# A change to a kernel

A Trainium2 kernel in raw Bass. Each change is traced through the code before it is run; then its result is given, and at the end why.

## The inputs

From the reference program:

~~~python
kernel_name = 'mk_gnn_resnorm_d1_gnn_r8_8547be'
_drawn_inputs = setup_inputs
def setup_inputs(seed: int=0):
    np.random.seed(seed)
    _w = jnp.asarray
    def _rec_inputs():
        import jax
        import jax.numpy as jnp
        _gk = jax.random.key(seed)
        x = -0.0001006 + 1 * jax.random.normal(jax.random.fold_in(_gk, 1), (12500, 96), jnp.float32)
        _s = jax.random.randint(jax.random.fold_in(_gk, 2), (200000,), 0, 12500, jnp.int32)
        _d = jax.random.randint(jax.random.fold_in(_gk, 3), (200000,), 0, 12500, jnp.int32)
        _loop = jnp.arange(12500, dtype=jnp.int32)
        src = jnp.concatenate([_s, _d, _loop])
        dst = jnp.concatenate([_d, _s, _loop])
        _o = jnp.argsort(dst, stable=True)
        src = src[_o]
        dst = dst[_o]
        edge_attr_96 = 5.93493e-05 + 1.00006 * jax.random.normal(jax.random.fold_in(_gk, 11), (412500, 96), jnp.float32)
        return (x, src, dst, edge_attr_96)
    x, src, dst, edge_attr_96 = _rec_inputs()
    def _L0_gnn_setup():
        import jax, jax.numpy as jnp
        import numpy as np
        N_NODES = 6250
        N_EDGES = 100000
        IN_DIM = 96
        NUM_HEADS = 8
        HEAD_DIM = IN_DIM // NUM_HEADS
        key = jax.random.key(seed)
        ks = jax.random.split(key, 11)
        s = 1.0 / np.sqrt(IN_DIM)
        return {'x': jax.random.normal(ks[0], (N_NODES, IN_DIM), dtype=jnp.float32), 'edge_index': jax.random.randint(ks[1], (2, N_EDGES), 0, N_NODES, dtype=jnp.int64), 'edge_attr': jax.random.normal(ks[2], (N_EDGES, IN_DIM), dtype=jnp.float32), 'Wq': jax.random.normal(ks[3], (IN_DIM, IN_DIM), dtype=jnp.float32) * s, 'bq': jax.random.normal(ks[4], (IN_DIM,), dtype=jnp.float32) * s, 'Wk': jax.random.normal(ks[5], (IN_DIM, IN_DIM), dtype=jnp.float32) * s, 'bk': jax.random.normal(ks[6], (IN_DIM,), dtype=jnp.float32) * s, 'We': jax.random.normal(ks[7], (IN_DIM, IN_DIM), dtype=jnp.float32) * s, 'be': jax.random.normal(ks[8], (IN_DIM,), dtype=jnp.float32) * s, 'Wv': jax.random.normal(ks[9], (IN_DIM, IN_DIM), dtype=jnp.float32) * s, 'bv': jax.random.normal(ks[10], (IN_DIM,), dtype=jnp.float32) * s}
    _L0_gnn_all = _L0_gnn_setup()
    _L0_gnn_in = {k: v for k, v in _L0_gnn_all.items() if k in ('Wq', 'bq', 'Wk', 'bk', 'We', 'be', 'Wv', 'bv')}
    del _L0_gnn_all
    return {'x': x, 'src': src, 'dst': dst, 'edge_attr_96': edge_attr_96, 'L0_gnn_Wq': _L0_gnn_in['Wq'], 'L0_gnn_bq': _L0_gnn_in['bq'], 'L0_gnn_Wk': _L0_gnn_in['Wk'], 'L0_gnn_bk': _L0_gnn_in['bk'], 'L0_gnn_We': _L0_gnn_in['We'], 'L0_gnn_be': _L0_gnn_in['be'], 'L0_gnn_Wv': _L0_gnn_in['Wv'], 'L0_gnn_bv': _L0_gnn_in['bv']}
def setup_inputs(seed=0):
    import zlib
    import numpy as np
    out = dict(_drawn_inputs(seed))
    spreads = {}
    factors = {}
    for name, (base, spread) in spreads.items():
        noise = np.random.default_rng([zlib.crc32(name.encode()), seed]).standard_normal(out[name].shape)
        drawn = base * np.exp(spread * noise) if base else spread * noise
        out[name] = jnp.asarray(drawn.astype(out[name].dtype))
    for name, factor in factors.items():
        out[name] = (out[name] * factor).astype(out[name].dtype)
    return out
~~~

## The kernel

This version passes the check below. Parts that the changes do not touch are left out, as marked.

~~~python
from contextlib import ExitStack
import concourse.bass as bass
from concourse import mybir
ALU = mybir.AluOpType
ACT = mybir.ActivationFunctionType
AX_X = mybir.AxisListType.X
F32 = mybir.dt.float32
BF16 = mybir.dt.bfloat16
I32 = mybir.dt.int32
I16 = mybir.dt.int16
U8 = mybir.dt.uint8
P = 128
HEADS = 8
G = 4
CHUNK = P * G
WIN = 32
WIN_SHIFT = 5
PARTS = 3
SUM_LAG = 5
DEPTH = 4
TURN_LEAD = 3
COPY_LEAD = 2
Q_DEPTH = 2
# ... lines 24 to 27 left out
SEL = WIN * PARTS
# ... lines 29 to 36 left out
BASES = 8
# ... lines 38 to 45 left out
LAST = 2
# ... lines 47 to 58 left out
NP = 125
NP16 = 112
BATCH = 4
NOWHERE = -20000
FAR = 255
def at_least(engine, sem, value):
    if not (isinstance(value, int) and value <= 0):
        engine.wait_ge(sem, value)
# ... lines 67 to 76 left out
def run_batches(engine, step, batches, lag, shift=0, unroll=4, ahead=0):
    rounds = (batches - 1 - shift - ahead) // unroll
    for b in range(unroll + shift):
        step(b, b % unroll)
    with engine.Fori(1, rounds) as i:
        for u in range(unroll):
            step(i * unroll + u + shift, (u + shift) % unroll)
    for b in range(rounds * unroll + shift, batches + lag):
        step(b, b % unroll)
def gnn_kernel(nc, x, src, dst, edge_attr, Wq, bq, Wk, bk, We, be, Wv, bv, out):
    N, D = x.shape
# ... lines 88 to 90 left out
    DZ = D + HEADS
    C = (E + CHUNK - 1) // CHUNK
# ... lines 93 to 96 left out
    TILES = N // NP
    N_PAD = (N + WIN + P - 1) // P * P
# ... lines 99 to 101 left out
    assert NQ * NJ == FULL and FULL == C - 1 and NP * TILES == N
    BATCHES = TILES // BATCH
    NODES = NP * BATCH
    EARLY = BATCHES - LAST
    assert EARLY + OUT_LAG <= C // BLOCK
    assert TILES % BATCH == 0 and BATCHES % 4 == 1 and 1 << WIN_SHIFT == WIN
    assert N_PAD < 1 << 15 and SEL <= P
    assert G * D + 2 * WIN + G * HEADS <= 512  and DUP % G == 0 and BATCH * max(DZ, NP) <= 512 and NQ * G <= 512 and BATCH % 2 == 0
    kv_dram = nc.dram_tensor("kv_table", (N, 2 * D), F32)
# ... lines 111 to 115 left out
    with ExitStack() as ctx:
        def sb(name, shape, dt=F32):
            return ctx.enter_context(nc.sbuf_tensor(name, shape, dt))
        def sem(name):
            return ctx.enter_context(nc.semaphore(name))
# ... lines 121 to 144 left out
        msg_mem = sb("msg_mem", [P, MSG_RING * G * DZ])
        msg = msg_mem[:, :].rearrange("p (c g f) -> p c g f", g=G, f=DZ)
# ... lines 147 to 149 left out
        zero = sb("zero", [P, 1])
        pad_rows = x_res_mem[0:N_PAD - N, P:P + PARTS * D // 2].bitcast(BF16)
        accT = sb("accT", [P, N_PAD])
        xT = accT[0:DA, 0:N]
# ... lines 154 to 176 left out
        eaT = sb("eaT", [DA, DEPTH, CHUNK])
        away = sb("away", [SEL, 2, CHUNK], BF16)
        ohT = sb("ohT", [SEL, MSG_RING, CHUNK], BF16)
        oh = sb("oh", [P, DEPTH, G, WIN])
# ... lines 181 to 190 left out
        mean_var = sb("mean_var", [P, 2, BATCH, 2])
        eps = sb("eps", [P, 1])
        acc_out = sb("acc_out", [P, NP * BATCH])
        x_last = sb("x_last", [P, LAST * BATCH * D])[:, :].rearrange("p (u j d) -> p u j d", j=BATCH, d=D)
# ... lines 195 to 198 left out
        acc_first = sb("acc_first", [P, 1])
        table_warm = sb("table_warm", [P, 1])
        std = sb("std", [P, 2, BATCH])
        std_inv = sb("std_inv", [P, 2, BATCH])
        shift = sb("shift", [P, 2, BATCH])
        bank = [ctx.enter_context(nc.psum_tensor(f"bank{i}", [P, 512], F32)) for i in range(8)]
        e_ps = [bank[i][:, 0:G * D] for i in range(DEPTH)]
        sum_ps = [bank[i][0:DZ, G * D:G * D + WIN] for i in range(DEPTH)]
        weight_ps = [bank[i][:, G * D + WIN:G * D + WIN + G * HEADS] for i in range(DEPTH)]
        column_ps = [bank[i][:, G * D + WIN + G * HEADS:G * D + 2 * WIN + G * HEADS] for i in range(DEPTH)]
        late_ps = bank[DEPTH:2 * DEPTH]
        q_ps = bank[DEPTH:DEPTH + Q_DEPTH]
        turn_ps = bank[DEPTH + Q_DEPTH:DEPTH + Q_DEPTH + TURN_DEPTH]
        def sums_of(s, v):
            if isinstance(s, int) and s > C:
                return late_ps[(s - SUM_LAG) % DEPTH][0:DZ, G * D:G * D + WIN]
            return sum_ps[v]
# ... lines 216 to 261 left out
        acc_zeroed = sem("acc_zeroed")
# ... lines 263 to 275 left out
        pe_step = sem("pe_step")
# ... lines 277 to 287 left out
        acc_added = sem("acc_added")
# ... lines 289 to 306 left out
        f_rel_set = sem("f_rel_set")
        f_oh_built = sem("f_oh_built")
        f_sums_ready = sem("f_sums_ready")
        f_acc_added = sem("f_acc_added")
        f_chunk_done = sem("f_chunk_done")
        f_chunk_done_act = sem("f_chunk_done_act")
        acc_turned = sem("acc_turned")
        x_last_in = [sem(f"x_last_in{i}") for i in range(LAST)]
        z_step = sem("z_step")
        y_attended = sem("y_attended")
        res_added = sem("res_added")
        stats_made = sem("stats_made")
        var_ready = sem("var_ready")
        eps_set = sem("eps_set")
        acc_first_set = sem("acc_first_set")
        rooted = sem("rooted")
        std_inverted = sem("std_inverted")
        mean_negated = sem("mean_negated")
        coef_ready = sem("coef_ready")
        y_ready = sem("y_ready")
        y_stored = [sem(f"y_stored{i}") for i in range(LAST)]
        early_step = sem("early_step")
        early_seen = sem("early_seen")
        x_early_in = sem("x_early_in")
        early_rooted = sem("early_rooted")
        early_stored = sem("early_stored")
        def nodes(table, b, lo, hi):
            return table[bass.ds(b * NODES + lo * BATCH, (hi - lo) * BATCH), :].rearrange("(p j) d -> p j d", j=BATCH)
        def query_nodes(b, lo, hi):
            return q_dram[bass.ds((b * NODES + lo * BATCH) * PARTS, (hi - lo) * (BATCH * PARTS)), :].rearrange(
                "(p j k) d -> p j k d", j=BATCH, k=PARTS)
        NODE_PARTS = [(0, NP16), (NP16, NP)]
        def landed_half(engine, c, u):
            if isinstance(c, int):
                engine.wait_ge(off_b_in[u // HALF], 16 * (c // RING + 1))
# ... lines 342 to 356 left out
        def load_bases(engine, first):
            return nc.values_load_multi_w_load_instructions(
                base_tab[0:1, bass.ds(first, BASES)], engines=(engine.engine,), min_val=0, max_val=N - 1,
                skip_runtime_bounds_check_because=IN_TAB)[1]
        def taken(engine, sem, value=1):
# ... lines 362 to 364 left out
        def further_pass(engine, chunk, every=None, after=None):
            reach = engine.value_load(most[0:1, 0:1], min_val=0, max_val=N)
            with engine.If(reach > 0):
                with engine.Fori(0, C) as c:
                    if every is not None:
                        every(c)
                    extra = engine.value_load(extra_tab[0:1, bass.ds(c, 1)], min_val=0, max_val=N // WIN)
# ... lines 372 to 383 left out
        def within(node):
            return nc.s_assert_within(node, 0, N - 1, skip_runtime_bounds_check_because=
                                      "a chunk's windows end with the one that holds its greatest destination")
        def load_edges(engine, s, g):
# ... lines 388 to 390 left out
            for edge, slot, chunks in parts:
                engine.dma_start(ea[:, slot:slot + chunks, :, :].rearrange("p c g d -> p c (g d)"),
                                 edge_attr[bass.ds(edge, chunks * CHUNK), :].rearrange(
# ... lines 394 to 401 left out
        def load_offsets(engine, s, h):
            count = min(HALF, C - s) if isinstance(s, int) else HALF
            engine.dma_start(off_b[:, h * HALF:h * HALF + count, :], off_dram[bass.ds(s * CHUNK, count * CHUNK)].rearrange(
                "(a c r) -> a c r", a=1, c=count).to_broadcast((SEL_LOAD, count, CHUNK))).then_inc(off_b_in[h], 16)
# ... lines 406 to 411 left out
        def groups_gathered(s, u):
            return G if isinstance(s, int) and s == SP_CHUNK else gathered.get(u, G)
        def load_row_sources(engine, chunk, groups, idx, landed_sem):
            engine.dma_start(idx[:, :].rearrange("a (g p) -> a g p", p=P), src[bass.ds(chunk * CHUNK, CHUNK)].rearrange(
                "(a p g) -> a g p", a=1, g=G)[:, G - groups:G, :], allow_slow_non_contiguous=True).then_inc(landed_sem, 16)
        def load_rows(engine, first, last, idx, rows, landed):
            for p0 in range(first, last, ROW_LOAD):
                count = min(ROW_LOAD, last - p0)
                nodes = nc.values_load_multi_w_load_instructions(
                    idx[0:1, p0:p0 + count], engines=(engine.engine,), min_val=0, max_val=N - 1,
                    skip_runtime_bounds_check_because="sources are numbers of nodes")[1]
                for r, node in zip(range(p0, p0 + count), nodes):
                    engine.dma_start(rows[r % P:r % P + 1, r // P, :].rearrange("a (r d) -> a r d", r=4),
                                     kv_dram[bass.ds(node, 1), :].rearrange("a (r d) -> a r d", r=4)).then_inc(landed[r % len(landed)], 16)
# ... lines 426 to 438 left out
        def _(sp):
# ... lines 440 to 451 left out
            sp.dma_start(base_all[:, :], base_dram.rearrange("(a c) -> a c", a=1).to_broadcast((P, C))).then_inc(tabs_in, 16)
            sp.wait_ge(pad_zeroed, 1)
            sp.dma_start(q_dram[N * PARTS:N_PAD * PARTS, :].rearrange("(n k) d -> n (k d)", k=PARTS), pad_rows).then_inc(pad_stored, 16)
            def load_queries(u, base):
                sp.dma_start(q_win[:, u, :], q_dram[bass.ds(base * PARTS, SEL_READ), :]).then_inc(q_win_in[u // HALF], 16)
# ... lines 457 to 481 left out
            def half_round(s, h, bases, u):
                sp.wait_ge(pe_step, s - HALF)
                sp.sem_inc(loads_allowed, 1)
                t = s + AHEAD
                if not isinstance(s, int) or t < C:
                    load_offsets(sp, t, h)
                    for k in range(min(HALF, C - t) if isinstance(s, int) else HALF):
                        base = sp.value_load(base_tab[0:1, bass.ds(t + k, 1)], min_val=0, max_val=N - 1) if bases is None else bases[k]
# ... lines 490 to 508 left out
            for first in range(0, AHEAD + HALF, BASES):
                first_bases = load_bases(sp, first)
                for k in range(min(BASES, AHEAD + HALF - first)):
# ... lines 512 to 519 left out
            with sp.Fori(4, rounds) as i:
                block_now[:] = [i]
                for g in range(BLOCK // HALF):
                    if g % 2 == 0:
                        bases = load_bases(sp, i * BLOCK + g * HALF + AHEAD)
# ... lines 525 to 531 left out
            def further(c, extra):
                base = sp.value_load(base_tab[0:1, bass.ds(c, 1)], min_val=0, max_val=N - 1)
                first_edge = first_edge_of(c)
                sp.dma_start(ea[:, 0, :, :].rearrange("p g d -> p (g d)"),
                             edge_attr[bass.ds(first_edge, CHUNK), :].rearrange("(p g) d -> p (g d)", g=G)).then_inc(f_ea_in, 16)
                sp.dma_start(f_dst, dst16_dram[bass.ds(c * CHUNK, CHUNK)].rearrange(
                    "(a r) -> a r", a=1).to_broadcast((SEL, CHUNK))).then_inc(f_dst_in, 16)
                sp.dma_start(q_win[0:SEL, 0, :], q_dram[bass.ds(base * PARTS, SEL), :]).then_inc(f_q_win_in, 16)
                with sp.Fori(0, extra) as j:
                    taken(sp, f_load_go)
                    row = within(base + (j + 1) * WIN)
                    sp.dma_start(q_win[0:SEL, 0, :], q_dram[bass.ds(row * PARTS, SEL), :]).then_inc(f_q_win_in, 16)
                taken(sp, f_chunk_done)
            sp.wait_ge(early_step, (EARLY + OUT_LAG) * OUT_STEPS)
            store_early(EARLY - 1)
            for e in range(LAST):
                for lo, hi in NODE_PARTS:
                    sp.dma_start(x_last[lo:hi, e, :, :], nodes(x, EARLY + e, lo, hi)).then_inc(x_last_in[e], 16)
            sp.wait_ge(acc_added, C)
            sp.wait_ge(early_stored, 32 * (EARLY + OUT_LAG))
            def again(b):
                for lo, hi in NODE_PARTS:
                    sp.dma_start(x_early[lo:hi, :, :], nodes(x, b, lo, hi)).then_inc(f_ea_in, 16)
                taken(sp, f_load_go)
                for lo, hi in NODE_PARTS:
                    sp.dma_start(nodes(out, b, lo, hi), y_normed[lo:hi, :, :]).then_inc(f_q_win_in, 16)
# ... lines 558 to 564 stand in the diff
                sp.wait_ge(y_stored[e], 32)
        @block.gpsimd
        def _(pool):
            nc.gpsimd.iota(iota_i, pattern=[[1, P]], base=0, channel_multiplier=0).then_inc(iota_made, 1)
            nc.gpsimd.iota(part_i[:, :], pattern=[[0, 1]], base=0, channel_multiplier=1).then_inc(iota_made, 1)
            pool.wait_ge(iota_made, 2)
            nc.gpsimd.iota(sel_row_i[:, :], pattern=[[0, 1]], base=0,
                           channel_multiplier=(512 + PARTS - 1) // PARTS).then_inc(iota_made, 1)
            nc.gpsimd.iota(limit_tab, pattern=[[1, C]], base=SUM_LAG - STEP_COPY, channel_multiplier=0).then_inc(iota_made, 1)
            pool.wait_ge(iota_made, 4)
            for j in range(NJ):
                for lo, hi in ((0, NP16), (NP16, NQ)):
                    pool.dma_start(dst_nat[lo:hi, j * CHUNK:(j + 1) * CHUNK].bitcast(I32), dst[lo * NJ * CHUNK:hi * NJ * CHUNK].rearrange(
                        "(q j r) -> q j r", q=hi - lo, j=NJ)[:, j, :]).then_inc(dst_in, 16)
# ... lines 579 to 589 left out
            nc.gpsimd.memset(accT[:, N:N_PAD], 0.0).then_inc(acc_zeroed, 1)
            pool.wait_ge(acc_zeroed, 1)
# ... lines 592 to 604 left out
            for j in range(NJ):
                pool.wait_ge(range_step, j + 1)
                nc.gpsimd.tensor_scalar(by_group(off8[:, j * CHUNK:(j + 1) * CHUNK]), by_edge(dst_nat[:, j * CHUNK:(j + 1) * CHUNK]),
                                        lohi[0:NQ, 0, j:j + 1], float(FAR), ALU.subtract, ALU.min).then_inc(off8_made, 1)
            pool.wait_ge(range_step, NJ + 1)
            nc.gpsimd.tensor_scalar(by_group(off8_end), by_edge(dst_end_row), lohi_end[:, 0:1], float(FAR), ALU.subtract, ALU.min).then_inc(off8_made, 1)
# ... lines 611 to 619 left out
            def step(s, u, _):
                slot = u % KV_RING
                room = max(KV_RING // 2, KV_RING - max(0, s - KV_RING) // 6) if isinstance(s, int) else KV_RING // 2
                at_least(pool, msg_ready, s - room + 1)
# ... lines 624 to 627 left out
                    pool.wait_ge(src_copied, s + IDX_GROUP if not isinstance(s, int) else min(s + IDX_GROUP, C))
                pool.sem_inc(slots_taken, 1)
                for g in range(groups_gathered(s, u)):
                    pool.indirect_dma_start(kv[:, slot, g, :], None, kv_dram[:, :],
                                            bass.IndirectOffsetOnAxis(ap=src_idx[:, u % IDX_RING, g:g + 1], axis=0)
                                            ).then_inc(kv_in[slot], 16)
            run_steps(pool, step, C, 0, unroll=BLOCK, first=2)
            def gather(c):
                taken(pool, f_src_in)
                for g in range(G):
                    pool.indirect_dma_start(kv[:, 0, g, :], None, kv_dram[:, :],
                                            bass.IndirectOffsetOnAxis(ap=src_idx[:, 0, g:g + 1], axis=0)
                                            ).then_inc(f_kv_in, 16)
            def further(c, extra):
# ... lines 642 to 661 stand in the diff
            def node_batch(b, u):
                h = u % 2
                if not isinstance(b, int) or b < BATCHES:
                    wait_batch(pe, x_in_landed, b, u)
                    at_least(pe, x_copied, b - 1)
                    for j in range(BATCH):
                        last = nc.tensor.transpose(bank[h][0:D, j * NP:(j + 1) * NP], x_in[0:NP, u, j, :],
                                                   ident[0:NP, 0:NP])
                    last.then_inc(x_turned, 1)
                if not isinstance(b, int) or b >= 1:
                    if isinstance(b, int) and b == 1:
                        pe.wait_ge(w_kvq_in, 16 * 6)
                    m = b - 1
                    pe.wait_ge(x_copied, b)
                    at_least(pe, kv_evac_act, m - 1)
                    at_least(pe, kv_evac_dve, m - 1)
# ... lines 678 to 688 left out
            for b in range(BATCHES + 1):
                node_batch(b, b % 4)
                j = b - TURN_DST
                if 0 <= j < NJ:
                    pe.wait_ge(dst_float, 1)
                    at_least(pe, rel_made, j)
                    turn(j, dst_nat, bank[6], dst_turned)
                elif NJ <= j < 2 * NJ:
# ... lines 697 to 699 left out
            def query_batch(b, u):
                at_least(pe, q_first_off, b - 3)
# ... lines 702 to 715 left out
            pe.wait_ge(columns_made, DEPTH)
            def step(s, u, _):
                n, v, w, t = s - SUM_LAG, u % DEPTH, (u - SUM_LAG) % MSG_RING, s + TURN_LEAD
                projecting = not isinstance(s, int) or 0 <= s < C
                summing = not isinstance(s, int) or n >= 0
                if projecting:
                    pe.wait_ge(ea_turned, s + 1)
                    at_least(pe, kq_done, s - Q_DEPTH + 1)
# ... lines 724 to 733 left out
                elif s >= C:
                    pe.wait_ge(msg_ready, n + 2 if s == C else n + 1)
                if early(s, u) and u in range(STEP_TILE, STEP_TILE + 2 * BATCH, 2) and projecting:
                    if u == STEP_TILE:
                        pe.wait_ge(early_step, early_done(s, u, 1))
                    last = nc.tensor.transpose(q_ps[u % Q_DEPTH][0:NP, G * D:G * D + DZ],
                                               acc_out[0:DZ, :].rearrange("f (p j) -> f j p", j=BATCH)[:, (u - STEP_TILE) // 2, :], ident[0:DZ, 0:DZ])
                if summing:
                    for g in range(G):
                        last = nc.tensor.matmul(sums_of(s, v), msg[:, w, g, :], oh[:, w % DEPTH, g, :],
                                                start=(g == 0), stop=(g == G - 1), skip_group_check=True)
                if projecting or summing:
                    last.then_inc(pe_step, 1)
                if not isinstance(s, int) or t < C:
# ... lines 748 to 750 left out
                    at_least(pe, ea_turned, t - TURN_DEPTH + 1)
# ... lines 752 to 754 left out
            run_steps(pe, step, C, SUM_LAG, lead=TURN_LEAD, unroll=BLOCK, ahead=EA_RING + EA_GROUP, first=4)
# ... lines 756 to 786 left out
            def again(b):
                taken(pe, f_oh_built)
                for j in range(BATCH):
                    last = nc.tensor.transpose(bank[2][0:NP, j * DZ:(j + 1) * DZ],
                                               acc_out[0:DZ, :].rearrange("f (p j) -> f j p", j=BATCH)[:, j, :], ident[0:DZ, 0:DZ])
                last.then_inc(f_sums_ready, 1)
            further_pass(pe, further, None, again)
            pe.wait_ge(acc_added, C)
            acc_cols = accT[0:DZ, EARLY * NODES:N].rearrange("f (b p j) -> f b j p", p=NP, j=BATCH)
            def turn_back(b, u):
                h = u % 2
                at_least(pe, y_attended, b - 1)
                for j in range(BATCH):
                    last = nc.tensor.transpose(bank[h][0:NP, j * DZ:(j + 1) * DZ], acc_cols[:, b, j, :], ident[0:DZ, 0:DZ])
                last.then_inc(acc_turned, 1)
            for b in range(LAST):
                turn_back(b, b % 4)
        @block.scalar
        def _(act):
# ... lines 806 to 809 left out
            def node_batch(b, u):
                h = u % 2
                if not isinstance(b, int) or b < BATCHES:
# ... lines 813 to 815 left out
                    nc.scalar.copy(xT[:, bass.ds(b * (BATCH * NP), BATCH * NP)], bank[h][0:DA, 0:BATCH * NP]).then_inc(x_copied, 1)
# ... lines 817 to 826 left out
            def copy_sources(s, u):
                count = max(0, min(IDX_GROUP, C - s)) if isinstance(s, int) else IDX_GROUP
                if count > 0:
                    nc.scalar.copy(src_idx[:, u:u + count, :], src_tab[:, bass.ds(s * G, count * G)].rearrange(
# ... lines 831 to 855 left out
            def step(s, u, _):
                m, t, w = s - 1, s + DEPTH, (u + DEPTH) % RING
                if not isinstance(s, int) or 0 <= m < C:
                    act.wait_ge(score_ready, m + 1)
                    nc.scalar.activation(msg[:, (u - 1) % MSG_RING, :, D:DZ],
                                         score[:, (u - 1) % 2, :].rearrange("p (g h) -> p g h", g=G), ACT.Exp)
                    nc.scalar.activation(weight_ps[(u - 1) % DEPTH], score[:, (u - 1) % 2, :], ACT.Exp).then_inc(exp_done, 1)
                if not isinstance(s, int) or t < C:
# ... lines 864 to 869 left out
                    if isinstance(s, int) and s == -1:
                        nc.scalar.copy(accT[:, N // 2:N], acc_first[:, 0:1].to_broadcast((P, N - N // 2))).then_inc(acc_zeroed, 1)
                if u % IDX_GROUP == 0 and (not isinstance(s, int) or s > 0):
                    copy_sources(s + IDX_AHEAD, (u + IDX_AHEAD) % IDX_RING)
                if u == STEP_ROOT and early(s, u) and (not isinstance(s, int) or s >= 0):
                    act.wait_ge(early_step, early_done(s, u, 12))
                    nc.scalar.activation(std[0:NP, 0, :], mean_var[0:NP, 0, :, 1], ACT.Sqrt, bias=eps[0:NP, 0:1]).then_inc(early_rooted, 1)
# ... lines 877 to 889 left out
            run_steps(act, step, C, 1, lead=DEPTH, unroll=BLOCK, ahead=IDX_RING + EA_GROUP, first=4)
            def further(c, extra):
# ... lines 892 to 894 left out
                nc.scalar.activation(msg[:, 0, :, D:DZ], score[:, 0, :].rearrange("p (g h) -> p g h", g=G),
                                     ACT.Exp).then_inc(f_exp_done, 1)
                taken(act, f_chunk_done_act)
            def sources(c):
                nc.scalar.copy(src_idx[:, 0, :], src_tab[:, bass.ds(c * G, G)]).then_inc(f_src_in, 1)
                act.wait_ge(f_kv_in, (c + 1) * (16 * G))
            act.wait_ge(most_ready, 1)
            def again(b):
                taken(act, f_score_ready)
                nc.scalar.activation(std[0:NP, 0, :], mean_var[0:NP, 0, :, 1], ACT.Sqrt, bias=eps[0:NP, 0:1]).then_inc(f_exp_done, 1)
            further_pass(act, further, sources, again)
            act.wait_ge(eps_set, 1)
            nc.scalar.activation(table_warm[:, :], eps[:, :], ACT.Sqrt)
            def output(b, u):
                if 1 <= b <= LAST:
                    h = (u - 1) % 2
                    act.wait_ge(var_ready, b)
                    nc.scalar.activation(std[0:NP, h, :], mean_var[0:NP, h, :, 1], ACT.Sqrt, bias=eps[0:NP, 0:1]).then_inc(rooted, 1)
# ... lines 913 to 919 stand in the diff
            for b in range(LAST + 2):
                output(b, b)
        @block.vector
        def _(dve):
            for h in range(2):
                nc.vector.memset(bank[h][D:DA, 0:BATCH * NP], 1.0).then_inc(x_ones_set, 1)
            nc.vector.memset(eps[:, :], EPS_LN).then_inc(eps_set, 1)
            nc.vector.memset(acc_first[0:D, :], 0.0).then_inc(acc_first_set, 1)
            nc.vector.memset(acc_first[D:P, :], 1e-6).then_inc(acc_first_set, 1)
            nc.vector.memset(zero[:, :], 0.0).then_inc(zero_set, 1)
            dve.wait_ge(iota_made, 4)
            nc.vector.tensor_copy(iota[:, :], iota_i).then_inc(ident_step, 1)
            nc.vector.tensor_copy(part[:, :], part_i[:, :]).then_inc(ident_step, 1)
            nc.vector.tensor_scalar(sel_row_i[:, :], sel_row_i[:, :], 9, None, ALU.logical_shift_right).then_inc(ident_step, 1)
            dve.wait_ge(ident_step, 3)
            nc.vector.tensor_copy(sel_row[:, :], sel_row_i[:, :]).then_inc(ident_step, 1)
            nc.vector.tensor_scalar(minus_row[:, :], sel_row_i[:, :], -1.0, None, ALU.mult).then_inc(minus_row_set, 1)
            nc.vector.tensor_tensor(ident[:, :], iota[:, :], part[:, 0:1].to_broadcast((P, P)), ALU.is_equal).then_inc(ident_ready, 1)
# ... lines 938 to 941 left out
            nc.vector.tensor_scalar(limit_tab, limit_tab, OUT_LAG - 1, NODES, ALU.subtract, ALU.mult).then_inc(limits_made, 1)
            dve.wait_ge(w_kvq_in, 16 * 6)
            nc.vector.tensor_scalar(w_kvq[:, 2 * D:3 * D], w_kvq[:, 2 * D:3 * D], QSCALE, None, ALU.mult).then_inc(w_q_scaled, 1)
# ... lines 945 to 971 left out
            def ranges():
# ... lines 973 to 975 left out
                nc.vector.tensor_tensor(lohi_i[0:NQ, 2, :], lohi[0:NQ, 1, :], lohi[0:NQ, 0, :], ALU.subtract).then_inc(range_step, 1)
                nc.vector.tensor_copy(lohi_end_i[:, 0:1], lohi_end[:, 0:1]).then_inc(range_step, 1)
                nc.vector.tensor_tensor(lohi_end_i[:, 2:3], lohi_end[:, 1:2], lohi_end[:, 0:1], ALU.subtract).then_inc(range_step, 1)
# ... lines 979 to 983 left out
            def tables():
                dve.wait_ge(tabs_in, 32)
                dve.wait_ge(limits_made, 3)
                nc.vector.tensor_tensor(limit_tab, limit_tab, base_tab, ALU.subtract).then_inc(limits_made, 1)
# ... lines 988 to 993 left out
            def offsets(k):
# ... lines 995 to 998 left out
                nc.vector.tensor_tensor(rel_cg, rel_cg, base_all[:, lo:hi].unsqueeze(2).to_broadcast((P, hi - lo, G)),
                                        ALU.subtract).then_inc(node_id_ready, 1)
# ... lines 1001 to 1004 left out
            for b in range(1, BATCHES + 1):
# ... lines 1006 to 1010 left out
                elif NJ <= j < 2 * NJ:
                    sources(j - NJ)
                elif j == 2 * NJ:
                    ranges()
                node_batch(b - 1)
            def query_batch(b, u):
                if not isinstance(b, int) or b < BATCHES:
                    dve.wait_ge(q_first, b + 1)
                    at_least(dve, q_parts_ready, b - 1)
                    nc.vector.tensor_tensor(q_rest[0:NP, u % 2, :, :], bank[2 + u][0:NP, 0:BATCH * D].rearrange("p (j d) -> p j d", d=D),
                                            q_out[0:NP, u, :, 0, :], ALU.subtract).then_inc(q_first_off, 1)
                if not isinstance(b, int) or b >= 1:
                    dve.wait_ge(q_second, b)
                    nc.vector.tensor_tensor(q_out[0:NP, (u - 1) % 4, :, 2, :], q_rest[0:NP, (u - 1) % 2, :, :],
                                            q_out[0:NP, (u - 1) % 4, :, 1, :], ALU.subtract).then_inc(q_parts_ready, 1)
            for b in range(BATCHES + 1):
# ... lines 1027 to 1030 left out
                elif 1 <= k <= REL_PIECES:
                    offsets(k - 1)
            repeated_away()
            for i in range(DEPTH):
                nc.vector.tensor_copy(column_ps[i], iota[:, 0:WIN]).then_inc(columns_made, 1)
            dve.sem_inc(early_step, OUT_LAG * OUT_STEPS)
            def rooted_out(b_sums, zi, yb, j):
                heads = b_sums[:, 0:D].rearrange("p (h d) -> p h d", d=HD)
                return heads, zi[:, j, :].unsqueeze(2).to_broadcast((NP, HEADS, HD)), yb[:, j, :].rearrange("p (h d) -> p h d", d=HD)
            def early_output(s, u):
                if u == STEP_COPY:
                    b = early_batch(s, u)
                    dve.wait_ge(acc_added, s - SUM_LAG)
                    nc.vector.tensor_copy(acc_out[0:DZ, :], accT[0:DZ, bass.ds(b * NODES, NODES)]).then_inc(early_step, 1)
                if u in range(STEP_TILE, STEP_TILE + 2 * BATCH, 2):
                    j = (u - STEP_TILE) // 2
                    sums = q_ps[u % Q_DEPTH][0:NP, G * D:G * D + DZ]
                    nc.vector.reciprocal(z_early[0:NP, j, :], sums[:, D:DZ]).then_inc(early_step, 1)
                    dve.wait_ge(early_step, early_done(s, u, 2 + 2 * j))
                    heads, weights, attended = rooted_out(sums, z_early[0:NP], y_early[0:NP], j)
                    nc.vector.tensor_tensor(attended, heads, weights, ALU.mult).then_inc(early_step, 1)
                if u == STEP_RES:
                    dve.wait_ge(early_step, early_done(s, u, 9))
                    dve.wait_ge(x_early_in, 32 * (s // BLOCK) if isinstance(s, int) else s - u)
                    nc.vector.tensor_tensor(y_early[0:NP], y_early[0:NP], x_early[0:NP], ALU.add).then_inc(early_step, 1)
# ... lines 1056 to 1061 left out
                if u == STEP_MEAN:
                    dve.wait_ge(early_step, early_done(s, u, 11))
                    dve.sem_inc(early_seen, 1)
                    for j in range(BATCH):
                        last = nc.vector.bn_aggr(mean_var[0:NP, 0, j, :], y_stats[0:NP, 0, j, :])
                    last.then_inc(early_step, 1)
                if u == STEP_INV:
                    dve.wait_ge(early_rooted, s // BLOCK if isinstance(s, int) else (s - u) // BLOCK)
                    nc.vector.reciprocal(std_inv[0:NP, 0, :], std[0:NP, 0, :]).then_inc(early_step, 1)
                if u == STEP_NORM:
                    dve.wait_ge(early_step, early_done(s, u, 13))
                    if not isinstance(s, int) or s // BLOCK > OUT_LAG:
                        dve.wait_ge(early_stored, 32 * (s // BLOCK) if isinstance(s, int) else s - u)
                    for j in range(BATCH):
# ... lines 1076 to 1081 stand in the diff
                scores = not isinstance(s, int) or 0 <= a < C
                messages = not isinstance(s, int) or 0 <= m < C
                sums = not isinstance(s, int) or n >= 0
                if not isinstance(s, int) or s >= 0:
# ... lines 1086 to 1098 stand in the diff
                    nc.vector.tensor_tensor(acc, sums_of(s, v), acc, ALU.add).then_inc(acc_added, 1)
                if scores:
                    here, block = groups_gathered(a, u), a // BLOCK if isinstance(a, int) else block_now[0]
                    if u in gathered:
                        before = 0 if u == SP_CHUNK else 16 * gathered[SP_CHUNK]
                        dve.wait_ge(kv_in[ua], block * (16 * sum(gathered.values())) + (before + 16 * gathered[u] + 16))
                    else:
                        landed(dve, kv_in, a, ua, 16 * G, u)
                    if here < G:
                        for rows_in in sp_rows_in if u == SP_CHUNK else act_rows_in:
                            dve.wait_ge(rows_in, block * (16 * P) + (0 if u == SP_CHUNK else 16 * P))
                        rows = sp_rows if u == SP_CHUNK else act_rows
                        nc.vector.tensor_tensor(kqe[:, here:G, :], rows[:, :, 0:D],
                                                q_ps[u % Q_DEPTH][:, here * D:G * D].rearrange("p (g d) -> p g d", g=G - here), ALU.mult)
                    nc.vector.tensor_tensor(kqe[:, 0:here, :], kv[:, ua, 0:here, 0:D],
                                            q_ps[u % Q_DEPTH][:, 0:here * D].rearrange("p (g d) -> p g d", g=here), ALU.mult).then_inc(kq_done, 1)
                    dve.wait_ge(kq_done, a + 1)
                    nc.vector.tensor_tensor(kqe[:, :, :], kqe[:, :, :],
                                            e_ps[v].rearrange("p (g d) -> p g d", g=G), ALU.mult).then_inc(kqe_done, 1)
                if scores:
                    dve.wait_ge(kqe_done, a + 1)
                    nc.vector.tensor_reduce(raw_score[:, :], kqe[:, :, :].rearrange("p g (h d) -> p (g h) d", d=HD),
                                            AX_X, ALU.add).then_inc(heads_summed, 1)
                if messages:
                    dve.wait_ge(exp_done, m + 1)
                    nc.vector.tensor_tensor(oh[:, um % DEPTH, :, :], column_ps[um % DEPTH].unsqueeze(1).to_broadcast((P, G, WIN)),
                                            rel[:, bass.ds(m * G, G)].unsqueeze(2).to_broadcast((P, G, WIN)),
                                            ALU.is_equal)
                    weights = weight_ps[um % DEPTH].rearrange("p (g h) -> p g h", g=G)
                    place = (u - 1) % BLOCK
                    here = groups_gathered(m, place)
                    if here < G:
                        rows = sp_rows if place == SP_CHUNK else act_rows
                        nc.vector.tensor_tensor(msg[:, um % MSG_RING, here:G, 0:D].rearrange("p g (h d) -> p g h d", d=HD),
                                                rows[:, :, D:2 * D].rearrange("p g (h d) -> p g h d", d=HD),
                                                weights[:, here:G, :].unsqueeze(3).to_broadcast(
                                                    (P, G - here, HEADS, HD)), ALU.mult)
                    nc.vector.tensor_tensor(msg[:, um % MSG_RING, 0:here, 0:D].rearrange("p g (h d) -> p g h d", d=HD),
                                            kv[:, um, 0:here, D:2 * D].rearrange("p g (h d) -> p g h d", d=HD),
                                            weights[:, 0:here, :].unsqueeze(3).to_broadcast(
                                                (P, here, HEADS, HD)), ALU.mult).then_inc(msg_ready, 1)
                k = s + COPY_LEAD
                if not isinstance(s, int) or 0 <= k < C:
# ... lines 1142 to 1149 stand in the diff
            block_now = [0]
            def bases_of(i):
                bases = []
                block_now[:] = [i]
                def base_of(u):
                    if u % BASES == 0:
                        bases[:] = load_bases(dve, i * BLOCK + u - SUM_LAG)
                    return bases[u % BASES]
                return base_of
            run_steps(dve, step, C, SUM_LAG, bases_of, lead=COPY_LEAD, unroll=BLOCK, ahead=DEPTH + EA_GROUP, first=4)
            def further(c, extra):
                base = dve.value_load(base_tab[0:1, bass.ds(c, 1)], min_val=0, max_val=N - 1)
                def find_queries():
                    taken(dve, f_id_set)
                    nc.vector.tensor_tensor(f_ohT, f_dst, f_node_id[:, 0:1].to_broadcast((SEL, CHUNK)),
                                            ALU.is_equal).then_inc(f_ohT_built, 1)
                    taken(dve, f_q_added)
                nc.vector.tensor_tensor(f_node_id[:, :], sel_row[0:SEL, :], base_all[0:SEL, bass.ds(c, 1)], ALU.add).then_inc(f_id_set, 1)
                taken(dve, f_dst_in, 16)
                find_queries()
                with dve.Fori(0, extra) as j:
                    dve.sem_inc(f_load_go, 1)
                    nc.vector.tensor_scalar(f_node_id[:, :], f_node_id[:, :], float(WIN), None, ALU.add).then_inc(f_id_set, 1)
                    find_queries()
                dve.wait_ge(f_kv_in, (c + 1) * (16 * G))
                nc.vector.tensor_tensor(kqe[:, :, :], kv[:, 0, :, 0:D],
                                        q_ps[0][:, 0:G * D].rearrange("p (g d) -> p g d", g=G), ALU.mult).then_inc(f_kq_done, 1)
                taken(dve, f_kq_done)
                taken(dve, f_e_ready)
                nc.vector.tensor_tensor(kqe[:, :, :], kqe[:, :, :],
                                        e_ps[0].rearrange("p (g d) -> p g d", g=G), ALU.mult).then_inc(f_kqe_done, 1)
                taken(dve, f_kqe_done)
                nc.vector.tensor_reduce(raw_score[:, :], kqe[:, :, :].rearrange("p g (h d) -> p (g h) d", d=HD),
                                        AX_X, ALU.add).then_inc(f_heads_summed, 1)
# ... lines 1184 to 1186 left out
                nc.vector.tensor_tensor(msg[:, 0, :, 0:D].rearrange("p g (h d) -> p g h d", d=HD),
                                        kv[:, 0, :, D:2 * D].rearrange("p g (h d) -> p g h d", d=HD),
                                        msg[:, 0, :, D:DZ].unsqueeze(3).to_broadcast((P, G, HEADS, HD)),
                                        ALU.mult).then_inc(f_msg_ready, 1)
                nc.vector.tensor_copy(f_rel[:, :], rel[:, bass.ds(c * G, G)]).then_inc(f_rel_set, 1)
                taken(dve, f_rel_set)
                with dve.Fori(0, extra) as j:
                    nc.vector.tensor_scalar(f_rel[:, :], f_rel[:, :], float(-WIN), None, ALU.add).then_inc(f_rel_set, 1)
                    taken(dve, f_rel_set)
                    nc.vector.tensor_tensor(f_oh, iota[:, 0:WIN].unsqueeze(1).to_broadcast((P, G, WIN)),
                                            f_rel[:, :].unsqueeze(2).to_broadcast((P, G, WIN)),
                                            ALU.is_equal).then_inc(f_oh_built, 1)
                    taken(dve, f_sums_ready)
                    acc = accT[0:DZ, bass.ds(within(base + (j + 1) * WIN), WIN)]
                    nc.vector.tensor_tensor(acc, sum_ps[1], acc, ALU.add).then_inc(f_acc_added, 1)
            def again(b):
                taken(dve, f_ea_in, 32)
                nc.vector.tensor_copy(acc_out[0:DZ, :], accT[0:DZ, bass.ds(b * NODES, NODES)]).then_inc(f_oh_built, 1)
                taken(dve, f_sums_ready)
                for j in range(BATCH):
                    sums = bank[2][0:NP, j * DZ:(j + 1) * DZ]
                    nc.vector.reciprocal(z_early[0:NP, j, :], sums[:, D:DZ]).then_inc(f_kq_done, 1)
                    taken(dve, f_kq_done)
                    heads, weights, attended = rooted_out(sums, z_early[0:NP], y_early[0:NP], j)
                    nc.vector.tensor_tensor(attended, heads, weights, ALU.mult).then_inc(f_kqe_done, 1)
                    taken(dve, f_kqe_done)
                nc.vector.tensor_tensor(y_early[0:NP], y_early[0:NP], x_early[0:NP], ALU.add).then_inc(f_kqe_done, 1)
# ... lines 1214 to 1218 left out
                for j in range(BATCH):
                    last = nc.vector.bn_aggr(mean_var[0:NP, 0, j, :], y_stats[0:NP, 0, j, :])
                last.then_inc(f_score_ready, 1)
                taken(dve, f_exp_done)
                nc.vector.reciprocal(std_inv[0:NP, 0, :], std[0:NP, 0, :]).then_inc(f_kq_done, 1)
                taken(dve, f_kq_done)
                for j in range(BATCH):
                    last = nc.vector.tensor_scalar(y_normed[0:NP, j, :], y_early[0:NP, j, :], mean_var[0:NP, 0, j, 0:1],
                                                   std_inv[0:NP, 0, j:j + 1], ALU.subtract, ALU.mult)
                last.then_inc(f_load_go, 1)
            further_pass(dve, further, None, again)
            def output(b, u):
                h, v, w = u % 2, (u - 1) % OUT_RING, u % 2
                first = b < LAST
                second = 1 <= b <= LAST
                third = not isinstance(b, int) or b >= 2
                sums = bank[h][0:NP, 0:BATCH * DZ].rearrange("p (j f) -> p j f", f=DZ)
                zi, yb = z_inv[0:NP, h, :, :], y[0:NP, u, :, :]
                if first:
                    dve.wait_ge(acc_turned, b + 1)
                    nc.vector.reciprocal(zi, sums[:, :, D:DZ]).then_inc(z_step, 1)
                if first:
                    dve.wait_ge(z_step, b + 1)
# ... lines 1242 to 1247 stand in the diff
                        last = nc.vector.bn_stats(y_stats[0:NP, v % 2, j, :], y[0:NP, v, j, :])
# ... lines 1249 to 1259 stand in the diff
                    for j in range(BATCH):
                        last = nc.vector.bn_aggr(mean_var[0:NP, v % 2, j, :], y_stats[0:NP, v % 2, j, :])
                    last.then_inc(var_ready, 1)
            for b in range(LAST + 2):
                output(b, b)
_INS = ['x', 'src', 'dst', 'edge_attr_96', 'L0_gnn_Wq', 'L0_gnn_bq', 'L0_gnn_Wk', 'L0_gnn_bk',
        'L0_gnn_We', 'L0_gnn_be', 'L0_gnn_Wv', 'L0_gnn_bv']
def kernel(**inputs):
    import numpy as _np
    import concourse.bacc as _bacc
    from concourse import mybir as _mybir
    from concourse.bass_utils import run_bass_kernel_spmd as _run
    nc = _bacc.Bacc("TRN2", target_bir_lowering=False, num_devices=1)
# ... lines 1273 to 1281 left out
~~~

## The check

Each version is built for the chip and then run in the instruction-level simulator with its race detector on. The run must end, and the outputs must be finite and agree with the reference within bounds. A version can fail by a data race, a semaphore race, a deadlock, NaN or inf, wrong values, a read of memory that it has not written, or a refusal by the build. The simulator fills memory that was never written with NaN and refuses most reads of bytes that still belong to an earlier tile. The race detector takes semaphore waits and drains, with what follows from them, as order. Queue order serves between TensorE's matmuls and transposes, except in the row-tile case below; on another engine it does not order a compute instruction's write after an earlier compute instruction's read, whatever the distance. It also counts as data races, when nothing orders them, two engines on one PSUM bank and 32-partition quadrant, reads included; two matmuls from different row tiles of one tiling mode into one bank and quadrant; and two Pool instructions in which different Q7 cores both read or both write the same 16 partitions, the cores being counted from each operand's start partition. A wait on an engine's compute instruction covers its earlier compute instructions. Most reads of SBUF or PSUM bytes last written under another tensor's name are refused, padding included.

## Change 1, to the kernel above

~~~diff
--- before.py
+++ after.py
@@ -558,7 +558,7 @@
                 taken(sp, f_q_win_in, 32)
             further_pass(sp, further, None, again)
             for e in range(LAST):
-                sp.wait_ge(y_ready, e + 1)
+                sp.wait_ge(y_ready, 2 * e + 2)
                 for lo, hi in NODE_PARTS:
                     sp.dma_start(nodes(out, EARLY + e, lo, hi), y[lo:hi, e, :, :]).then_inc(y_stored[e], 16)
             for e in range(LAST):
@@ -642,20 +642,6 @@
                 pool.sem_inc(f_looked, 1)
             pool.wait_ge(most_ready, 1)
             further_pass(pool, further, gather)
-            def finish(b, u):
-                if b < LAST:
-                    pool.wait_ge(y_attended, b + 1)
-                    pool.wait_ge(x_last_in[b], 32)
-                    nc.gpsimd.tensor_tensor(y[0:NP, u, :, :], y[0:NP, u, :, :], x_last[0:NP, u, :, :], ALU.add).then_inc(res_added, 1)
-                if not isinstance(b, int) or b >= 2:
-                    w = u % 2
-                    pool.wait_ge(std_inverted, b - 1)
-                    nc.gpsimd.tensor_tensor(shift[0:NP, w, :], zero[0:NP, 0:1].to_broadcast((NP, BATCH)), mean_var[0:NP, w, :, 0],
-                                            ALU.subtract).then_inc(mean_negated, 1)
-                    pool.wait_ge(mean_negated, b - 1)
-                    nc.gpsimd.tensor_tensor(shift[0:NP, w, :], shift[0:NP, w, :], std_inv[0:NP, w, :], ALU.mult).then_inc(coef_ready, 1)
-            for b in range(LAST + 2):
-                finish(b, b)
         @block.tensor
         def _(pe):
             pe.wait_ge(ident_ready, 1)
@@ -913,7 +899,7 @@
                 if not isinstance(b, int) or b >= 2:
                     v = (u - 2) % OUT_RING
                     act.wait_ge(coef_ready, b - 1)
-                    for j in range(BATCH):
+                    for j in range(BATCH // 2):
                         last = nc.scalar.activation(y[0:NP, v, j, :], y[0:NP, v, j, :], ACT.Identity,
                                                     scale=std_inv[0:NP, v % 2, j:j + 1], bias=shift[0:NP, v % 2, j:j + 1])
                     last.then_inc(y_ready, 1)
@@ -1076,6 +1062,7 @@
                         last = nc.vector.tensor_scalar(y_normed[0:NP, j, :], y_early[0:NP, j, :], mean_var[0:NP, 0, j, 0:1],
                                                        std_inv[0:NP, 0, j:j + 1], ALU.subtract, ALU.mult)
                     last.then_inc(early_step, OUT_STEPS - 13)
+            last_bases = []
             def step(s, u, base):
                 a, m, n = s, s - 1, s - SUM_LAG
                 ua, um, v = u % KV_RING, (u - 1) % KV_RING, u % DEPTH
@@ -1086,13 +1073,22 @@
                     dve.wait_ge(pe_step, a + 1)
                 if not isinstance(s, int) or 1 <= a <= C:
                     dve.wait_ge(score_ready, a)
-                elif a > C:
+                elif a > C + 1:
                     dve.wait_ge(acc_added, n)
                 if isinstance(s, int) and n == 0:
                     dve.wait_ge(acc_zeroed, 3)
                 if early(s, u) and scores:
                     early_output(s, u)
-                if sums:
+                if isinstance(s, int) and s >= C - 1:
+                    if s == C - 1:
+                        last_bases[:] = load_bases(dve, C - BASES)
+                    for k in {C - 1: (n, n + 1, n + 2), C: (), C + 1: ()}.get(s, (n,)):
+                        if k > n:
+                            dve.wait_ge(pe_step, k + SUM_LAG + 1)
+                            dve.wait_ge(acc_added, k)
+                        acc = accT[0:DZ, bass.ds(last_bases[k - (C - BASES)], WIN)]
+                        nc.vector.tensor_tensor(acc, sums_of(k + SUM_LAG, (k + SUM_LAG) % DEPTH), acc, ALU.add).then_inc(acc_added, 1)
+                elif sums:
                     if base is None:
                         base = dve.value_load(base_tab[0:1, bass.ds(n, 1)], min_val=0, max_val=N - 1)
                     acc = accT[0:DZ, bass.ds(base, WIN)]
@@ -1142,8 +1138,7 @@
                     dve.wait_ge(ea_flipped, k + 1)
                     nc.vector.tensor_copy(eaT[0:D, (u + COPY_LEAD) % DEPTH, :], turn_ps[(u + COPY_LEAD) % TURN_DEPTH][0:D, :]).then_inc(ea_turned, 1)
                 if isinstance(s, int) and s == -1:
-                    nc.vector.memset(accT[0:D, 0:N // 2], 0.0)
-                    nc.vector.memset(accT[D:P, 0:N // 2], 1e-6).then_inc(acc_zeroed, 1)
+                    nc.vector.tensor_copy(accT[:, 0:N // 2], acc_first[:, 0:1].to_broadcast((P, N // 2))).then_inc(acc_zeroed, 1)
                 if scores:
                     dve.wait_ge(heads_summed, a + 1)
                     nc.vector.tensor_scalar(score[:, ua % 2, :], raw_score[:, :], -5.0, 5.0, ALU.max, ALU.min).then_inc(score_ready, 1)
@@ -1242,6 +1237,9 @@
                     nc.vector.tensor_tensor(yb.rearrange("p j (h d) -> p j h d", d=HD),
                                             sums[:, :, 0:D].rearrange("p j (h d) -> p j h d", d=HD),
                                             zi.unsqueeze(3).to_broadcast((NP, BATCH, HEADS, HD)), ALU.mult).then_inc(y_attended, 1)
+                    dve.wait_ge(y_attended, b + 1)
+                    dve.wait_ge(x_last_in[b], 32)
+                    nc.vector.tensor_tensor(yb, yb, x_last[0:NP, b, :, :], ALU.add).then_inc(res_added, 1)
                 if second:
                     dve.wait_ge(res_added, b)
                     for j in range(BATCH):
@@ -1249,11 +1247,16 @@
                     last.then_inc(stats_made, 1)
                 if third:
                     dve.wait_ge(rooted, b - 1)
-                    at_least(dve, y_ready, b - 3)
-                    at_least(dve, coef_ready, b - 2)
                     if second:
                         dve.wait_ge(stats_made, b)
                     nc.vector.reciprocal(std_inv[0:NP, w, :], std[0:NP, w, :]).then_inc(std_inverted, 1)
+                    dve.wait_ge(std_inverted, b - 1)
+                    nc.vector.scalar_tensor_tensor(shift[0:NP, w, :], mean_var[0:NP, w, :, 0], -1.0, std_inv[0:NP, w, :],
+                                                   ALU.mult, ALU.mult).then_inc(coef_ready, 1)
+                    for j in range(BATCH // 2, BATCH):
+                        last = nc.vector.tensor_scalar(y[0:NP, b - 2, j, :], y[0:NP, b - 2, j, :], mean_var[0:NP, w, j, 0:1],
+                                                       std_inv[0:NP, w, j:j + 1], ALU.subtract, ALU.mult)
+                    last.then_inc(y_ready, 1)
                 if second:
                     if not third:
                         dve.wait_ge(stats_made, b)
~~~

### Trace

1. The hunks in order.
- sp: the wait before each final store becomes `y_ready, 2 * e + 2`, with e = 0, 1.
- pool: `finish` is removed (the residual add into `y`, `shift`, and the increments of `res_added`, `mean_negated`, `coef_ready`).
- act: only j = 0, 1 of each last batch are normalised. The increment of `y_ready` stays.
- dve step: `last_bases` is new, and `a > C` becomes `a > C + 1`.
- dve step: from s = C - 1 on, the window sums are added on a new schedule, touching `accT`, `sums_of` and `acc_added`.
- dve step: the two memsets of the first half of `accT` become one copy from `acc_first`.
- dve output: the residual add moves here.
- dve output: two waits go, `shift` is made by `scalar_tensor_tensor`, and j = 2, 3 are normalised with an increment of `y_ready`.

2. New tail of sums, in numbers. E = 412500 and CHUNK = 512 give C = 806, and `last_bases` covers chunks 798 to 805. At s = 805, n = 800 and k = 800, 801, 802 use indices 2, 3, 4. Steps 806 and 807 add nothing. Steps 808, 809, 810 add 803, 804, 805 with indices 5, 6, 7. The adds total 800 + 6 = 806, so `acc_added, C` is still reached.

3. Can DVE hang at s = 805 on `pe_step, k + SUM_LAG + 1`, which is 807 and then 808? PE step 806 has n = 801 and waits `msg_ready` for n + 2 = 803. PE step 807 waits for n + 1 = 803. DVE made message 803 in its step 804, so `msg_ready` already stands at 804. PE step 805 needs `kq_done` 804, and DVE has given 805. The printed waits do not form a cycle. Lines 724 to 733 of PE are left out and are not judged.

4. Do the early sums sit where DVE reads them? Step 806 is not above C, so PE writes `sum_ps[2]`, bank 2. Step 807 writes `late_ps[802 % 4]`, which is bank 6. DVE calls `sums_of(k + SUM_LAG, ...)` with 805, 806, 807 and gets banks 1, 2, 6, the same places.

5. Bank sharing during that stretch. PE may run step 808 at once, since `msg_ready` 804 suffices, and it writes bank 7. DVE at 805 reads banks 1, 2, 6, then bank 5 for q, bank 1 for e and bank 0 for weights and columns. PE step 809 writes bank 4 after `msg_ready` 805, behind the last read of that bank for chunk 804. PE step 810 writes bank 5 after `msg_ready` 806, behind the chunk 805 product. The bank 2 weights and columns of chunk 802 were read before `msg_ready` 803. ACT writes weights of 804 in bank 0 and of 805 in bank 1; the latter waits for `score_ready` 806, which follows the sum read of bank 1. No pair is left unordered here.

6. Overlapping windows in `accT` need each add to see the previous one. k = 801 waits `acc_added` 801 and k = 802 waits 802, both counted after the preceding add. At s = 808 the new `elif a > C + 1` waits `acc_added` 803, then 804 and 805. The skipped wait at 807 belongs to a step that adds nothing.

7. Who writes `acc_first` before the new copy? DVE does, by two memsets at its start over 0:D and D:P, all 128 partitions. DVE's later `dve.wait_ge(ident_step, 3)` waits on later DVE instructions and so covers those memsets. The rows carry 0 and 1e-6 as the removed memsets did. `acc_zeroed` still gets one each from pool, act and dve, so the wait for 3 holds.

8. Residual add on DVE. For b = 0 it waits `y_attended` 1 and `x_last_in[0]` 32, then adds `x_last[0:NP, 0]` in place; b = 1 is alike. All operands start at partition 0. `res_added` becomes 1 and 2, which `second` waits for at b = 1, 2. No printed wait needs pool's removed increments: `coef_ready` is now made by DVE, and `mean_negated` was waited for only inside `finish`.

9. Coefficients on DVE. At b = 2, `rooted` 1 precedes the reciprocal, `std_inverted` 1 precedes the `scalar_tensor_tensor`, and w = 0 matches batch 0's `mean_var`. b = 3 uses w = 1. The result is -mean times 1/std, as before. The tensor operands are SBUF at partition 0, and the two pointer scalars of `tensor_scalar` are both F32. DVE overwrites `y` j = 2, 3 after the `bn_stats` reads, which `stats_made` or `rooted` covers. ACT overwrites j = 0, 1 after `coef_ready`. The halves are disjoint.

10. Now the counter of the stores. `y_ready` has four increments: ACT batch 0, DVE batch 0, ACT batch 1, DVE batch 1. sp waits for 2 before storing batch 0. Can two arrive without ACT batch 0?

11. ACT at b = 2 runs in this order: `act.wait_ge(var_ready, b)` for 2, the Sqrt with `rooted` going to 2, then `act.wait_ge(coef_ready, b - 1)` and two activations on batch 0 with `y_ready`. So `rooted` 2 is raised ahead of ACT's work on batch 0.

12. DVE at b = 2 normalises its half of batch 0, raising `y_ready`, and then gives `var_ready` 2. At b = 3 it waits only for `rooted` 2 and its own `std_inverted` 2, then normalises j = 2, 3 of batch 1 and raises `y_ready` again. Nothing there waits for ACT's batch 0 increment. The removed `at_least(dve, y_ready, b - 3)` was void at b = 3 as well.

13. So the first wait for 2 can be met by DVE batch 0 plus DVE batch 1, while ACT is still writing `y[0:NP, 0, 0:2]`. After `rooted` 2, ACT has two activations left while DVE has a reciprocal, one small product and two `tensor_scalar`. The Trainium skill's ScalarE page puts an activation near 186 ns plus 0.83 ns per element, with more for pointer operands, so the contest is close. In either order the wait does not single out its increments, and the store of batch 0 is not ordered behind ACT's writes.

14. The second wait, for 4, takes all four increments and is sound. That does not help the first store, which has already been issued.

15. Forecast: the tail of sums, the initialisation and the arithmetic trace through. The fault met is `sp.wait_ge(y_ready, 2 * e + 2)` at e = 0, which different increments from ACT and DVE can satisfy. A semaphore race is expected first; the same gap could instead be named a data race on `y`.

Verdict before the run: it fails with a semaphore race (chance of passing: 5 in 100).

### Result

The version failed with a semaphore race.

~~~text
SemaphoreRace: SP (I-8118) waits for semaphore $244 y_ready >= 2, which can be met by DVE (I-28632) (incremented it to 1), Activation (I-22101) (incremented it to 2) and also by DVE (I-28632) (incremented it to 1), Activation (I-22101) (incremented it to 2), Activation (I-22104) (incremented it to 4): on hardware the wait may pass after either.
~~~

## Trying a fix

Steps 10 to 13 found this: SP's `y_ready >= 2` counts DVE's 1 and Activation's 2, yet Activation's 4 is offered too; the increment to 3, DVE's second by the code, goes unnamed. Each engine can have its own count; idle `mean_negated` can be renamed to serve.

~~~diff
--- before.py
+++ after.py
@@ -322,5 +322,5 @@
         rooted = sem("rooted")
         std_inverted = sem("std_inverted")
-        mean_negated = sem("mean_negated")
+        y_half_ready = sem("y_half_ready")
         coef_ready = sem("coef_ready")
         y_ready = sem("y_ready")
@@ -559,5 +559,6 @@
             further_pass(sp, further, None, again)
             for e in range(LAST):
-                sp.wait_ge(y_ready, 2 * e + 2)
+                sp.wait_ge(y_ready, e + 1)
+                sp.wait_ge(y_half_ready, e + 1)
                 for lo, hi in NODE_PARTS:
                     sp.dma_start(nodes(out, EARLY + e, lo, hi), y[lo:hi, e, :, :]).then_inc(y_stored[e], 16)
@@ -1257,5 +1258,5 @@
                         last = nc.vector.tensor_scalar(y[0:NP, b - 2, j, :], y[0:NP, b - 2, j, :], mean_var[0:NP, w, j, 0:1],
                                                        std_inv[0:NP, w, j:j + 1], ALU.subtract, ALU.mult)
-                    last.then_inc(y_ready, 1)
+                    last.then_inc(y_half_ready, 1)
                 if second:
                     if not third:
~~~

`y_ready` now counts only ACT's two increments and the renamed semaphore only DVE's two, each in its engine's order. Waiting for e + 1 on both puts the store of batch e behind both halves, and both totals reach 2. The number of semaphores is unchanged. The remaining risks are a left-out use of `mean_negated`, which is unlikely, and a second fault in the new tail of sums that the first message hid. Chance of passing: 88 in 100.

The patched version passed the check.

The run confirms the cause: with one count for each engine the check passes, and the build shows that no left-out line needs the name `mean_negated`. It does not show the patched version on a chip, where it was not run. The patch cures the fault, since sp waits for both halves of the batch that it stores. It gives up nothing of the change: both engines still normalise their halves, and DVE gains no wait.

## Why change 1 failed

The rule is the check's: an increment that a wait for at least a count did not count is safe when it is ordered after the wait or after the increments counted. DVE's increment for batch 1 is ordered after neither sp's wait nor ACT's increment for batch 0. Before the change ACT alone raised `y_ready`, in its own order, so e + 1 named the batch.

A chip could be harmed: the Trainium skill's overview says engines synchronise only through semaphores, so the store may read `y` j = 0, 1 before ACT has normalised it. That was not run.

The trace in hindsight. The forecast was right. Steps 10 to 13 decided it, and they hold.

Recounted: 800 adds plus 6 give 806; indices 2, 3, 4 and 5, 6, 7; banks 1, 2, 6 for the early sums. All agree. The data race on `y` offered in step 15 is the same gap, and the patched version lacks it. That version keeps the tail of sums, the `acc_first` copy and the residual add on DVE, so its pass bears out the conclusions of steps 2 to 9 as far as the check goes, though no run tested those hunks alone. Step 3 set aside PE lines that were left out.

To carry over. When work that one engine signalled is split between two engines, look for a cumulative wait on a shared semaphore, and ask whether one engine's increments for a later batch can stand in for the other's missing one.
